# A change to a kernel

A Trainium2 kernel in raw Bass. Each change is traced through the code before it is run; then its result is given, and at the end why.

## The inputs

From the reference program:

~~~python
kernel_name = 'mk_vit_tower_postln_d4_tok_img768_r4_2fa9ba'
~~~

The reference program's inputs, by name, type and shape:

~~~text
x: float32 [64, 3, 96, 96]
L0_tok_W_proj: float32 [192, 768]
L0_tok_b_proj: float32 [192]
L0_attn_W_up: float32 [192, 576]
L0_attn_conv_w: float32 [288, 1, 4]
L0_attn_conv_b: float32 [288]
L0_attn_Wq: float32 [288, 288]
L0_attn_Wk: float32 [288, 288]
L0_attn_Wv: float32 [288, 288]
L0_attn_Wi: float32 [864, 8]
L0_attn_bi: float32 [8]
L0_attn_Wf: float32 [864, 8]
L0_attn_bf: float32 [8]
L0_attn_norm_w: float32 [288]
L0_attn_skip: float32 []
L0_attn_W_down: float32 [288, 192]
L0_ffn_w_in: float32 [1024, 192]
L0_ffn_g_in: float32 [192]
L0_ffn_w_out: float32 [192, 512]
L0_ffn_g_out: float32 [512]
L1_attn_w_qkv: float32 [576, 192]
L1_attn_b_qkv: float32 [576]
L1_attn_w_proj: float32 [192, 192]
L1_attn_b_proj: float32 [192]
L1_attn_projection: float32 [64, 16]
L1_ffn_ln1_g: float32 [192]
L1_ffn_ln1_b: float32 [192]
L1_ffn_qkv_w: float32 [192, 576]
L1_ffn_qkv_b: float32 [576]
L1_ffn_proj_w: float32 [192, 192]
L1_ffn_proj_b: float32 [192]
L1_ffn_ln2_g: float32 [192]
L1_ffn_ln2_b: float32 [192]
L1_ffn_gate_w: float32 [192, 8]
L1_ffn_w1: float32 [8, 192, 768]
L1_ffn_b1: float32 [8, 768]
L1_ffn_w2: float32 [8, 768, 192]
L1_ffn_b2: float32 [8, 192]
L2_attn_W_mem: float32 [192, 204]
L2_attn_conv_k: float32 [4, 1, 204]
L2_attn_W_q: float32 [192, 768]
L2_attn_theta_d_raw: float32 [1, 1, 12, 16, 4]
L2_attn_decay_slopes: float32 [12]
L2_attn_score_scale: float32 [12]
L2_attn_tanh_scale: float32 [12]
L2_attn_W_re: float32 [12, 16, 96]
L2_attn_W_im: float32 [12, 16, 96]
L2_attn_norm_scale: float32 [1, 1, 12, 16]
L2_attn_gate_W: float32 [192, 12]
L2_attn_gate_b: float32 [12]
L2_attn_skip_down_W: float32 [192, 48]
L2_attn_skip_up_W: float32 [48, 1152]
L2_attn_highway_scale: float32 [1, 1, 12, 1]
L2_attn_out_W: float32 [576, 192]
L2_ffn_gate_w: float32 [16, 192]
L2_ffn_shared_wg: float32 [2, 192, 768]
L2_ffn_shared_wu: float32 [2, 192, 768]
L2_ffn_shared_wd: float32 [2, 768, 192]
L2_ffn_wg: float32 [16, 192, 768]
L2_ffn_wu: float32 [16, 192, 768]
L2_ffn_wd: float32 [16, 768, 192]
L3_attn_w_in: float32 [576, 192]
L3_attn_w_out: float32 [192, 192]
L3_ffn_router_w: float32 [192, 8]
L3_ffn_wi: float32 [8, 192, 768]
L3_ffn_wo: float32 [8, 768, 192]
~~~

## The kernel

This version passes the check below. Parts that the changes do not touch are left out, as marked.

~~~python
from contextlib import ExitStack
import concourse.bass as bass
from concourse import mybir
F32 = mybir.dt.float32
BF16 = mybir.dt.bfloat16
ALU = mybir.AluOpType
ACT = mybir.ActivationFunctionType
AX = mybir.AxisListType.X
AXY = mybir.AxisListType.XY
D = 192
CH = 96
IMG = 36
# ... lines 13 to 15 left out
NP = NT // G
C = G * T
# ... lines 18 to 20 left out
BLOCK = 128
MAXB = 51
TOK = 64 * IMG
DEPTH = (TOK + BLOCK - 1) // BLOCK
WAY = 4
FF = 512
LAST = D + 2
# ... lines 28 to 37 left out
    def then(self, ins, sem=None):
# ... lines 39 to 52 left out
        self.psum, self.bank, self.cst = cst.get("psum"), 0, cst
        self.own, self.before = [], cst.get("semaphores", [])
# ... lines 55 to 177 left out
        ins = make(L.u)
# ... lines 179 to 217 left out
        py = S.ps([128, 4, 512])
# ... lines 219 to 251 left out
def clear_rows(sp, cst, half):
    shelves = cst["xs"].rearrange("(a p) n -> p a n", p=BLOCK)[:, half * 8 * DEPTH:(half + 1) * 8 * DEPTH + half]
    sp.dma_start(shelves, cst["zeros"][:].unsqueeze(1).broadcast_to([128, 8 * DEPTH + half, LAST])).then_inc(cst["clean"], 16)
def weights_mlstm(S, A):
    NH, DH, INNER, MC = 8, 36, 288, 3
# ... lines 257 to 298 left out
def stage_mlstm(nc, A, h, cst):
    NH, DH, INNER, MC = 8, 36, 288, 3
    QS = DH ** -0.5
    ident = cst["ident"]
    with Stage(nc, "ml", cst) as S:
# ... lines 304 to 307 left out
        wgx = S.sb("wgx", [128, 2, 128])
        wuv = S.sb("wuv", [128, 2, INNER])
        hT = S.sb("hT", [128, 2, 2, C])
# ... lines 311 to 313 left out
        xs = S.sb("xs", [128, MC, C])
# ... lines 315 to 331 left out
        bank = lambda b: S.psum[:, b, :]
        (s_w, s_fix, s_mean, s_wv, p_wuv, s_wuv, p_wg, c_wgm, p_wgx, s_gate, p_A, c_A, p_up, c_xm, c_z, c_conv, c_xs, c_sz, c_sk, g_y,
         p_v, c_v, g_f, g_e, g_l, g_line, g_i, g_m, g_t, g_r, p_q, c_q, p_k, c_k, p_t, c_thr, p_d, c_e, p_s, c_c,
         p_o, n_sum, c_sq, n_line, n_var, n_ln, n_root, c_hn, p_hn, y_line, c_y, p_y, c_add) = S.sems(
            *("w fix mean wv p_wuv wuv p_wg c_wgm p_wgx gate p_A c_A p_up c_xm c_z c_conv c_xs c_sz c_sk g_y "
              "p_v c_v g_f g_e g_l g_line g_i g_m g_t g_r p_q c_q p_k c_k p_t c_thr p_d c_e p_s c_c "
              "p_o n_sum c_sq n_line n_var n_ln n_root c_hn p_hn y_line c_y p_y c_add").split())
        def cols(u):
            return slice(u * T, u * T + T)
        def pair(b, n, rows=128):
            return bank(b)[0:rows, 0:n * C].rearrange("p (m n) -> p m n", n=C)
        def heads(b):
            return S.psum[0:T, b:b + G, 0:NH * 37].rearrange("p u (h n) -> p u h n", n=37)
        with nc.Block() as block:
            @block.sync
            def _(sp):
                S.arrived(sp, s_w)
                S.clear_before(sp)
                clear_rows(sp, cst, 0)
            @block.gpsimd
            def _(pool):
                def products(p):
                    pool.wait_ge(c_xs, MC * (p + 1))
                    pool.wait_ge(c_sz, p + 1)
                    if p >= 2:
                        pool.wait_ge(c_y, p - 1)
                    pool.tensor_tensor(scale[:, p % 2], sz[:], nw[:].unsqueeze(2).broadcast_to([128, MC, C]), ALU.mult)
                    pool.wait_ge(c_sk, p + 1)
                    pool.tensor_tensor(shift[:, p % 2], shift[:, p % 2], sz[:], ALU.mult).then_inc(g_y, 1)
                F = Chain(pool, s_fix)
                F.then(pool.memset(vs[:], 1.0))
                bits.constants(pool)
                for p in range(NP):
                    products(p)
                    if p in (5, 9):
                        rest.power(pool, p // 5 if p == 9 else 0)
                rest.power(pool, 2)
            @block.tensor
            def _(pe):
                def turn(p):
                    if p:
                        pe.wait_ge(c_v, p)
                    for k in range(2):
                        for u in range(G):
                            o = k * C + u * T
                            ins = pe.transpose(bank(0)[:, o:o + T], h[:, 2 * p + u, 64 * k:64 * k + 128], ident[0:T, 0:T])
                    ins.then_inc(p_A, 1)
                def up(p):
                    pe.wait_ge(c_A, p + 1)
                    if p:
                        pe.wait_ge(c_v, p)
                    def out(m):
                        b, half = ((0, 0), (0, 1), (1, 0), (2, 0), (4, 0), (4, 1))[m]
                        return bank(b)[:, half * C:half * C + C]
                    for m in range(2 * MC):
                        if p and m == 4:
                            pe.wait_ge(c_q, 2 * p - 1)
                            pe.wait_ge(g_i, p)
                        side = m in (2, 4, 5)
                        pe.matmul(out(m), wup[:, side, m * 128:(m + 1) * 128], hT[:, p % 2, side, :],
                                  start=m not in (1, 5), stop=False, skip_group_check=True)
                    for pair_of in ((0, 2), (1, 4), (3, 5)):
                        for side, m in enumerate(pair_of):
                            r = slice(64 - 64 * side, 128 - 64 * side)
                            ins = pe.matmul(out(m), wup[r, 1 - side, m * 128:(m + 1) * 128], hT[r, p % 2, 1 - side, :],
                                            start=False, stop=True, skip_group_check=True)
                            if m in (1, 2, 5):
                                ins.then_inc(p_up, 1)
                def values(p):
                    pe.wait_ge(c_xm, 2 * p + 2)
                    pe.wait_ge(c_z, 2 * p + 1)
                    for u in range(G):
                        if p:
                            pe.wait_ge(c_e, 4 * (p - 1) + u + 1)
                        pe.matmul(bank(u)[0:T, 0:INNER], hT[:, p % 2, u, cols(u)], wuv[:, u, :], start=True, stop=False)
                    for u in range(G):
                        r = slice(64 - 64 * u, 128 - 64 * u)
                        ins = pe.matmul(bank(u)[0:T, 0:INNER], hT[r, p % 2, 1 - u, cols(u)], wuv[r, 1 - u, :], start=False, stop=True)
                    ins.then_inc(p_v, 1)
                def project(p, w, b0, done, gate):
                    def out(m):
                        return bank(b0 + m // 2)[:, m % 2 * C:m % 2 * C + C]
# ... lines 414 to 430 stand in the diff
                    project(p, wq, 4, p_q, True)
                def keys(p):
                    if p:
                        pe.wait_ge(c_c, 4 * p)
                    project(p, wk, 6, p_k, False)
                def thresholds(p):
                    pe.wait_ge(g_t, p + 1)
                    for u in range(G):
                        ins = pe.transpose(bank(3)[0:T, u * NH:u * NH + NH], gf[:, 5, cols(u)], ident[0:NH, 0:NH])
                    ins.then_inc(p_t, 1)
                def scores(p):
                    pe.wait_ge(g_r, p + 1)
                    pe.wait_ge(g_m, 2 * p + 2)
                    pe.wait_ge(c_q, 2 * p + 2)
                    pe.wait_ge(c_k, 2 * p + 2)
                    pe.wait_ge(c_thr, p + 1)
                    if p:
                        pe.wait_ge(c_add, p)
                    if p == 4:
                        pe.wait_ge(bits.scaled, 1)
                    for u in range(G):
                        for a in range(2):
                            if p + 1 < NP:
                                pe.wait_ge(*((c_xm, 2 * p + 3 + a) if u == 0 else (c_z, 2 * p + 4)))
                            r = slice(64 * a, 64 * a + 64)
                            pe.matmul(bank(4 * u + a)[0:T, 0:4 * T], left[r, cols(u)], right[r, u].rearrange("p j n -> p (j n)"),
                                      start=True, stop=True).then_inc(p_d, 1)
                        if u == 0 and p + 1 < NP:
                            pe.wait_ge(c_z, 2 * p + 3)
                        for j in range(4):
                            for a in range(2):
                                r = slice(64 * a, 64 * a + 64)
                                ins = pe.matmul(bank(4 * u + 2 + a)[0:T, j * T:j * T + T], kT[r, j, cols(u)], qT[r, j, cols(u)],
# ... lines 464 to 469 stand in the diff
                            pe.wait_ge(c_c, 4 * p + 2 * u + a + 1)
                            if a == 0:
                                pe.wait_ge(c_c, 4 * p + 2)
                            for j in range(4):
# ... lines 474 to 480 stand in the diff
                        for m in range(MC):
                            at = (0, 128, INNER - 128)[m]
                            ins = pe.transpose(bank(2 + u)[:, m * T:m * T + T],
                                               hn[:, u].rearrange("p h n -> p (h n)")[:, at:at + 128], ident[0:T, 0:T])
                    ins.then_inc(p_hn, 1)
                def output(p):
                    pe.wait_ge(c_y, p + 1)
                    if p + 1 < NP:
                        pe.wait_ge(c_q, 2 * p + 4)
                    for u in range(G):
                        for k in range(MC):
                            r = slice(96 if k == MC - 1 else 0, 128)
                            ins = pe.matmul(bank(5)[0:T, u * D:u * D + D], y[r, k, cols(u)], wd[r, k, :], start=(k == 0), stop=(k == MC - 1))
                    ins.then_inc(p_y, 1)
                turn(0)
                pe.wait_ge(s_w, 1)
                up(0)
                for m in range(MC):
                    to = min((m + 1) * 128, INNER)
                    for k in range(8):
                        wT, w = (wqT, wgq) if k < 4 else (wkT, wgk)
                        pe.matmul(bank(3)[0:to - m * 128, m * 128:m * 128 + 128], wT[:, k % 4, m * 128:to], w[:, k % 4, :],
                                  start=(k == 0), stop=(k == 7))
                    for k in range(MC):
                        ins = pe.matmul(bank(5)[0:CH, m * 128:m * 128 + 128], wvT[:, k, m * CH:(m + 1) * CH], wgv[:, k, :],
                                        start=(k == 0), stop=(k == MC - 1))
                ins.then_inc(p_wg, 1)
                pe.wait_ge(s_wv, 1)
                for c in range(2):
                    for m in range(MC):
                        ins = pe.matmul(bank(6 + c)[:, 0:INNER], wupT[:, m, 64 * c:64 * c + 128], wv[:, m, :], start=(m == 0), stop=(m == MC - 1),
                                        skip_group_check=True)
                ins.then_inc(p_wuv, 1)
                pe.wait_ge(s_wuv, 1)
                values(0)
                pe.wait_ge(c_wgm, 1)
                for c in range(2):
                    for m in range(MC):
                        ins = pe.matmul(bank(6 + c)[:, INNER:INNER + 128], wupT[:, m, 64 * c:64 * c + 128], wgm[:, m, :],
                                        start=(m == 0), stop=(m == MC - 1))
# ... lines 521 to 526 stand in the diff
                up(1)
                for p in range(NP):
                    more = p + 1 < NP
                    scores(p)
                    if more:
                        values(p + 1)
# ... lines 533 to 541 stand in the diff
                    if p == 3:
                        pe.wait_ge(c_k, 2 * p + 4)
                        bits.totals(pe)
                    if more:
                        thresholds(p + 1)
                    if p + 2 < NP:
                        up(p + 2)
            @block.scalar
            def _(act):
                def turned(p):
                    act.wait_ge(p_A, p + 1)
                    act.copy(hT[:, p % 2], pair(0, 2)).then_inc(c_A, 1)
                def raised(p):
                    act.wait_ge(p_up, 3 * p + 2)
                    act.copy(xm[:, 0:2], pair(0, 2)).then_inc(c_xm, 1)
                    act.copy(xm[:, 2], bank(1)[:, 0:C]).then_inc(c_xm, 1)
                    act.wait_ge(p_up, 3 * p + 3)
                    act.copy(zr[:, 0], bank(2)[:, 0:C]).then_inc(c_z, 1)
                    act.copy(zr[:, 1:3], pair(4, 2)).then_inc(c_z, 1)
                def silu(p):
                    if p:
                        act.wait_ge(g_y, p)
                    for m in range(MC):
                        act.wait_ge(c_conv, MC * p + m + 1)
                        act.activation(xs[:, m], xc[:, m], ACT.Silu).then_inc(c_xs, 1)
                    act.wait_ge(c_z, 2 * p + 2)
                    act.activation(sz[:], zr[:], ACT.Silu).then_inc(c_sz, 1)
                    act.wait_ge(c_xs, MC * (p + 1))
                    if p >= 2:
                        act.wait_ge(c_y, p - 1)
                    act.activation(shift[:, p % 2], xs[:], ACT.Copy, scale=skip[:, 0:1]).then_inc(c_sk, 1)
                def decays(p):
                    for u in range(G):
                        for a in range(2):
                            i = 2 * u + a
                            act.wait_ge(p_d, 4 * p + i + 1)
                            if p:
                                act.wait_ge(c_c, 4 * (p - 1) + i + 1)
                            act.activation(dd[:, u, a], bank(4 * u + a)[0:T, 0:4 * T], ACT.Exp).then_inc(c_e, 1)
                def squares(p):
                    act.wait_ge(n_sum, p + 1)
                    act.activation(sq[:], heads(2)[:, :, :, 0:DH], ACT.Square).then_inc(c_sq, 1)
                def roots(p):
                    act.wait_ge(n_var, p + 1)
                    act.activation(sm[:, 4], sm[:, 3], ACT.Ln).then_inc(n_ln, 1)
                    act.wait_ge(n_ln, p + 1)
                    act.activation(sm[:, 4], sm[:, 4], ACT.Exp, scale=-0.5).then_inc(n_root, 1)
                def gates(p):
                    act.wait_ge(g_f, p + 1)
                    act.activation(gf[:, 1], gf[:, 1], ACT.Exp, scale=-1.0).then_inc(g_e, 1)
                    act.wait_ge(g_e, p + 1)
                    act.activation(gf[:, 1], gf[:, 1], ACT.Ln, bias=1.0).then_inc(g_l, 1)
                def queries(p):
                    act.wait_ge(g_i, p + 1)
                    for i in range(2):
                        act.wait_ge(p_q, 2 * p + i + 1)
                        act.copy(qT[:, 2 * i:2 * i + 2], pair(4 + i, 2, 128)).then_inc(c_q, 1)
                def thresholds(p):
                    act.wait_ge(p_t, p + 1)
                    if p:
                        act.wait_ge(n_var, p)
                    act.activation(thr[:].rearrange("p u h -> p (u h)"), bank(3)[0:T, 0:G * NH], ACT.Exp).then_inc(c_thr, 1)
                def spread_peaks(p):
                    act.wait_ge(g_m, 2 * p + 2)
                    for j in range(4):
                        ins = act.activation(right[:, :, j, :], gm[:].rearrange("p (u n) -> p u n", u=G), ACT.Identity, scale=pick[:, j:j + 1])
                    ins.then_inc(g_r, 1)
                turned(0)
                raised(0)
                silu(0)
                turned(1)
                act.preload_act_table_set(EXP_LN)
                gates(0)
                queries(0)
                spread_peaks(0)
                thresholds(0)
                raised(1)
                for p in range(NP):
                    more = p + 1 < NP
                    decays(p)
# ... lines 622 to 641 left out
            def _(dve):
# ... lines 643 to 659 left out
                def values(p):
                    dve.wait_ge(p_v, p + 1)
                    if p >= 2:
                        dve.wait_ge(p_o, p - 1)
# ... lines 664 to 686 left out
                def weigh(p):
                    for u in range(G):
                        dve.wait_ge(p_s, 2 * p + u + 1)
                        for a in range(2):
                            dve.wait_ge(c_e, 4 * p + 2 * u + a + 1)
                            dve.scalar_tensor_tensor(cc[:, u, a], bank(4 * u + 2 + a)[0:T, 0:4 * T], QS, dd[:, u, a],
                                                     ALU.mult, ALU.mult).then_inc(c_c, 1)
                def variances(p):
                    dve.wait_ge(p_o, p + 1)
# ... lines 696 to 755 left out
                dve.tensor_copy(wgx[:], S.psum[:, 6:8, INNER:INNER + 128]).then_inc(s_gate, 1)
# ... lines 757 to 807 left out
        self.bufs, self.bank, self.K = cst["ahead"]["bf"], S.psum[:, 7, :], None
# ... lines 809 to 871 left out
        bank = lambda b: S.psum[:, b, :]
# ... lines 873 to 1163 left out
    def __init__(self, S, h, groups, mv=None):
# ... lines 1165 to 1200 left out
def stage_performer(nc, A, h, cst):
    NH, DH, GR, M = 12, 16, 3, 64
    ident, same = cst["ident"], cst["same"]
    with Stage(nc, "pf", cst) as S:
        (wqk, wv, wo, proj) = cst["ahead"]["pf"]
        hT = S.sb("hT", [CH + 1, 2, 2, C])
# ... lines 1207 to 1216 left out
        bank = lambda b: S.psum[:, b, :]
        PO, BX, BY = 5, 6, 7
        (s_w, s_fix, s_half, p_A, c_A, p_q, c_q, p_k, c_k, p_v, c_v, p_fq, c_fq, p_fk, c_rl, c_fk, p_a, c_a,
         p_o, c_rd, c_o, p_y, c_y) = S.sems(
            *"w fix half p_A c_A p_q c_q p_k c_k p_v c_v p_fq c_fq p_fk c_rl c_fk p_a c_a p_o c_rd c_o p_y c_y".split())
        def cols(u):
            return slice(u * T, u * T + T)
        with nc.Block() as block:
# ... lines 1225 to 1231 left out
            def _(pool):
                F = Chain(pool, s_fix)
                F.then(pool.memset(hT[CH:CH + 1], 1.0))
# ... lines 1235 to 1240 left out
            def _(pe):
# ... lines 1242 to 1249 left out
                def project(p, b, m0):
                    for m in range(2):
                        for k in range(2):
                            n = CH + k
                            ins = pe.matmul(bank(b)[0:CH, m * C:m * C + C], wqk[0:n, k, (m0 + m) * CH:(m0 + m + 1) * CH],
                                            hT[0:n, p % 2, k, :], start=(k == 0), stop=(k == 1))
# ... lines 1256 to 1265 left out
                def values(p):
                    pe.wait_ge(c_q, p + 1)
                    for u in range(G):
                        for k in range(2):
                            n = CH + k
                            ins = pe.matmul(bank(BY)[0:T, u * D:u * D + D], hT[0:n, p % 2, k, cols(u)], wv[0:n, k, :],
                                            start=(k == 0), stop=(k == 1))
                    ins.then_inc(p_v, 1)
                def features(p, x, done):
                    for m in range(2):
                        for j in range(GR):
                            r = slice(32 * j, 32 * j + 32)
                            ins = pe.matmul(bank(j)[:, m * C:m * C + C], proj[r, :], x[r, m, :], start=(m == 0), stop=True,
                                            skip_group_check=True)
# ... lines 1280 to 1289 left out
                def products(t):
# ... lines 1291 to 1295 left out
                    for m in range(2):
                        for j in range(GR):
                            for e in range(2):
                                r = slice(64 * e, 64 * e + 64)
                                ins = pe.matmul(bank(2 * m + e)[0:T, j * T:j * T + T], fk[r, p % 2, j, m, cols(u)],
                                                fq[r, p % 2, j, m, cols(u)], start=(j == 0), stop=True, skip_group_check=True)
                        ins.then_inc(p_a, 1)
                def attend(t):
# ... lines 1304 to 1307 left out
                    for i in range(4):
                        pe.wait_ge(c_a, 4 * t + i + 1)
                        m, e = i // 2, i % 2
                        for total in range(2):
                            o = 2 * T * total + m * T
                            for j in range(GR):
                                w = half[:, e, :] if total else vz[:, p % 2, u, 3 * m + j, e, :]
                                ins = pe.matmul(bank(PO)[32 * j:32 * j + 32, o:o + T], w, aa[:, t % 2, i, j, :],
                                                start=(i == 0 and total == 0), stop=(e == 1), skip_group_check=True)
                    ins.then_inc(p_o, 1)
# ... lines 1318 to 1358 left out
            def _(act):
                def turned(p):
# ... lines 1361 to 1363 left out
                    act.copy(hT[0:CH, p % 2], bank(BX)[0:CH, 0:2 * C].rearrange("p (k n) -> p k n", k=2)).then_inc(c_A, 1)
# ... lines 1365 to 1374 left out
                def values(p):
                    act.wait_ge(p_v, p + 1)
                    if p >= 2:
                        act.wait_ge(p_o, 2 * (p - 1))
# ... lines 1379 to 1409 left out
            def _(dve):
# ... lines 1411 to 1417 left out
                def masked(t):
                    if t >= 2:
                        dve.wait_ge(p_o, t - 1)
# ... lines 1421 to 1424 left out
                def shares(t):
                    p, u = t // G, t % G
                    dve.wait_ge(p_o, t + 1)
# ... lines 1428 to 1473 left out
        ins = dve.bn_stats(self.st[:, t, :], self.src[:, t, :])
# ... lines 1475 to 1506 left out
def stage_attention(nc, A, h, cst):
    NH, DH, GR = 12, 16, 3
    ident, smask, side = cst["ident"], cst["smask"], cst["side"]
    with Stage(nc, "at", cst) as S:
# ... lines 1511 to 1513 left out
        hT = S.sb("hT", [CH + 1, 2, 2, C])
# ... lines 1515 to 1525 left out
        after = Rest(S, side, [(0, 8), (8, 16), (16, 20), (20, 22)], cst["mv"])
        bank = lambda b: S.psum[:, b, :]
        SC, TR, PO, BX, BY = (0, 1, 2), (3, 4), 5, 6, 7
        (s_w, s_fix, s_ready, s_line, s_var, s_root, s_r2, s_xn, p_A, c_A, p_q, c_q, p_k, c_k, p_v, c_v, p_s, c_mx, c_sub, c_e,
         p_t, c_t, p_o, c_rd, c_o, p_y, c_y) = S.sems(
            *"w fix ready line var root r2 xn p_A c_A p_q c_q p_k c_k p_v c_v p_s c_mx c_sub c_e p_t c_t p_o c_rd c_o p_y c_y".split())
        def cols(u):
            return slice(u * T, u * T + T)
        with nc.Block() as block:
# ... lines 1535 to 1539 left out
            def _(pool):
# ... lines 1541 to 1543 left out
                F.then(pool.memset(hT[CH:CH + 1], 1.0))
# ... lines 1545 to 1554 left out
            def _(pe):
# ... lines 1556 to 1566 left out
                def project(p, b, w, m, m0):
                    for k in range(2):
                        n = CH + k
                        ins = pe.matmul(bank(b)[0:CH, m * C:m * C + C], w[0:n, k, (m0 + m) * CH:(m0 + m + 1) * CH],
                                        hT[0:n, p % 2, k, :], start=(k == 0), stop=(k == 1))
# ... lines 1572 to 1585 left out
                def values(p):
                    pe.wait_ge(c_q, p + 1)
                    for u in range(G):
                        for k in range(2):
                            n = CH + k
                            ins = pe.matmul(bank(BY)[0:T, u * D:u * D + D], hT[0:n, p % 2, k, cols(u)], wv[0:n, k, :],
                                            start=(k == 0), stop=(k == 1))
                    ins.then_inc(p_v, 1)
                def scores(t):
# ... lines 1595 to 1597 left out
                    for j in range(GR):
                        if t:
                            pe.wait_ge(c_sub, GR * (t - 1) + j + 1)
                        pe.matmul(bank(SC[j])[0:T, 0:4 * T], identb[:], maskb[:], start=True, stop=False, skip_group_check=True)
                    for m in range(2):
                        for e in range(2):
                            for j in range(GR):
                                r = slice(32 * j, 32 * j + 32)
                                o = (2 * m + e) * T
                                ins = pe.matmul(bank(SC[j])[0:T, o:o + T], q[r, p % 2, m, cols(u)], kz[r, p % 2, m, e, cols(u)],
                                                start=False, stop=True, skip_group_check=True)
                    ins.then_inc(p_s, 1)
                def transposes(t, which):
                    pe.wait_ge(c_e, GR * t + GR)
# ... lines 1612 to 1617 left out
                def attend(t):
# ... lines 1619 to 1622 left out
                    for i in range(4):
                        pe.wait_ge(c_t, 4 * t + i + 1)
                        m, e = i // 2, i % 2
                        for total in range(2):
                            o = 2 * T * total + m * T
                            for j in range(GR):
                                w = half[:, e, :] if total else vz[:, p % 2, u, 3 * m + j, e, :]
                                ins = pe.matmul(bank(PO)[32 * j:32 * j + 32, o:o + T], w, pT[:, t % 2, i, j, :],
                                                start=(i == 0 and total == 0), stop=(e == 1), skip_group_check=True)
                    ins.then_inc(p_o, 1)
# ... lines 1633 to 1681 left out
            def _(act):
                def turned(p):
                    act.wait_ge(p_A, p + 1)
                    for k in range(2):
                        ins = act.activation(hT[0:CH, p % 2, k, :], bank(BX)[0:CH, k * C:k * C + C], ACT.Identity,
# ... lines 1687 to 1700 left out
                def turned_p(t, which):
                    for i in which:
                        act.wait_ge(p_t, 4 * t + i + 1)
                        if t >= 2:
                            act.wait_ge(p_o, t - 1)
                        act.copy(pT[:, t % 2, i], bank(TR[i % 2])[0:T, 0:GR * T].rearrange("p (j n) -> p j n", j=GR)).then_inc(c_t, 1)
                def exps(t):
                    for j in range(GR):
                        act.wait_ge(c_sub, GR * t + j + 1)
                        act.activation(pp[:, t % 2, j], pp[:, t % 2, j], ACT.Exp).then_inc(c_e, 1)
# ... lines 1711 to 1732 left out
            def _(dve):
# ... lines 1734 to 1750 left out
                def shares(t):
                    p, u = t // G, t % G
                    dve.wait_ge(p_o, t + 1)
# ... lines 1754 to 1816 left out
def send_rows(pool, cst, rows, TOP, tiles):
    for t in tiles:
        n = own(t)
        for c in range(TOP):
            at = bass.IndirectOffsetOnAxis(ap=cst["spots"][0:n, t, c:c + 1], axis=0)
            pool.indirect_dma_start(out=cst["xs"], out_offset=at, in_=rows[0:n, t, :], in_offset=None).then_inc(cst["sent"], 16)
# ... lines 1823 to 1851 left out
def make_route(kind):
# ... lines 1853 to 1856 left out
    def stage_route(nc, A, h, cst):
# ... lines 1858 to 1863 left out
        with Stage(nc, "rt_" + kind, cst) as S:
# ... lines 1865 to 1867 left out
            hT = S.sb("hT", [128, 2, 2, C])
# ... lines 1869 to 1873 left out
            both = S.sb("both", [T, NT, E]) if TOP == 2 else chose[:, :, 0]
# ... lines 1875 to 1885 left out
            (s_z, p_T, c_T, p_l, c_lo, c_m, p_m, c_slot, v, c_all, p_n, c_nb, p_e, c_d, c_e) = S.sems(
                *"z p_T c_T p_l c_lo c_m p_m c_slot v c_all p_n c_nb p_e c_d c_e".split())
            def turned(p):
                if kind == "swiglu":
                    return xT[:, :, p * C:(p + 1) * C]
                return hT[:, p % 2]
            with nc.Block() as block:
# ... lines 1893 to 1904 left out
                def _(pe):
# ... lines 1906 to 1915 left out
                    def logits(p):
# ... lines 1917 to 1921 left out
                        for u in range(G):
                            o, cols = (2 * p + u - groups[g][0]) * E, slice(u * T, (u + 1) * T)
# ... lines 1924 to 1952 left out
                def powers(act, g):
                    a, b = groups[g]
                    act.wait_ge(c_d, g + 1)
                    act.activation(lo[:, a:b, 0:E], lo[:, a:b, 0:E], ACT.Exp).then_inc(c_e, 1)
                @block.scalar
                def _(act):
# ... lines 1959 to 1973 left out
                    if gelu:
                        act.wait_ge(c_d, 1)
                        act.activation(sc[:, 1, :], sc[:, 0, :], ACT.Exp).then_inc(c_e, 1)
# ... lines 1977 to 1980 left out
                def _(dve):
# ... lines 1982 to 1986 left out
                    def sums(p):
                        at = slice(2 * p, 2 * p + 2)
# ... lines 1989 to 2012 left out
                    def place_rows(g):
                        a, b = groups[g]
                        n = b - a
                        if not gelu:
                            dve.wait_ge(c_e, g + 1)
# ... lines 2018 to 2050 left out
                    if gelu:
                        dve.wait_ge(c_e, 1)
# ... lines 2053 to 2124 left out
def make_blocks(kind):
# ... lines 2126 to 2137 left out
    def stage_blocks(nc, A, h, cst):
        ident, owner, place = cst["ident"], cst["owner"], cst["place"]
        shelves = cst["xs"].rearrange("(b p) n -> b p n", p=BLOCK)
# ... lines 2141 to 2144 left out
        with Stage(nc, "bl_" + kind, cst) as S:
# ... lines 2146 to 2171 left out
            s_all, s_w2, p_T, c_T, s_up, s_silu, s_hid, s_dn, c_y, c_line, c_var, g_root, c_z, c_to = S.sems(
# ... lines 2173 to 2179 left out
            with nc.Block() as block:
# ... lines 2181 to 2212 left out
                def _(pool):
# ... lines 2214 to 2217 left out
                    def scatter(n):
                        x, k = n % KY, n % KT
                        pool.wait_ge(c_z if last else c_y, n + 1)
# ... lines 2221 to 2237 left out
                def _(pe):
# ... lines 2239 to 2248 left out
                    def rise_wide(n):
# ... lines 2250 to 2252 left out
                        for j in range(HALF):
# ... lines 2254 to 2257 left out
                            for i, pair in enumerate(tiles_of_half(j)):
                                for side, (part, m) in enumerate(pair):
                                    o = part * HID + m * 128
                                    pe.matmul(up_tile(n, j, i, side), w[:, o:o + 128], xt[:, n % 2, side, :],
                                              start=(i == 0), stop=False, skip_group_check=True)
                    def rise_narrow(n):
                        w = w1[:, n % DEEP]
                        for j in range(HALF):
                            for i in range(3):
                                o = UP + (3 * j + i) * 128
                                for side in range(2):
                                    r = slice(64 - 64 * side, 128 - 64 * side)
                                    ins = pe.matmul(up_tile(n, j, i, side), w[r, o:o + 128], xt[r, n % 2, 1 - side, :],
                                                    start=False, stop=True, skip_group_check=True)
# ... lines 2272 to 2333 left out
                def _(dve):
# ... lines 2335 to 2390 left out
                    def level(n):
                        x = n % KEPT
                        dve.wait_ge(g_root, n + 1)
                        dve.tensor_scalar(y[:, x], y[:, x], mv[:, x, 0:1], rt[:, x:x + 1], ALU.subtract, ALU.mult).then_inc(c_z, 1)
# ... lines 2395 to 2428 left out
def stage_shared(nc, A, h, cst):
# ... lines 2430 to 2435 left out
    wg, iota, before, ones, upto, steps = [cst[k] for k in ("wgswiglu", "iota", "earlier", "ones", "upto", "steps")]
    with Stage(nc, "shared", cst) as S:
# ... lines 2438 to 2447 left out
        both = S.sb("both", [T, NT, E])
# ... lines 2449 to 2460 left out
        s_up, s_silu, s_hid, s_dn, s_acc, p_T, c_TA, c_TD, s_line, c_lo, c_m, c_slot, c_all, c_nb, c_d, c_e = S.sems(
            *"up silu hid dn acc p_T c_TA c_TD line c_lo c_m c_slot c_all c_nb c_d c_e".split())
# ... lines 2463 to 2470 left out
        with nc.Block() as block:
# ... lines 2472 to 2488 left out
            def _(pe):
# ... lines 2490 to 2497 left out
                def rise(n):
                    x, cols = n // NC, slice(n % NC * W, n % NC * W + W)
# ... lines 2500 to 2502 left out
                    for j in range(3):
                        if n:
                            pe.wait_ge(s_hid, (n - 1) * 3 + j + 1)
                        for i in range(2):
                            for part in range(2):
                                o = part * HID + (2 * j + i) * 128
                                pe.matmul(up[j][:, part * 2 + i, :], w[:, o:o + 128], xT[:, part, cols],
                                          start=(i == 0), stop=False, skip_group_check=True)
                    for j in range(3):
                        for i in range(2):
                            m = 2 * HID + (2 * j + i) * 128
                            for part in range(2):
                                r = slice(64 - 64 * part, 128 - 64 * part)
                                ins = pe.matmul(up[j][:, part * 2 + i, :], w[r, m:m + 128], xT[r, 1 - part, cols],
                                                start=False, stop=True, skip_group_check=True)
                        ins.then_inc(s_up, 1)
                def logits(p, n):
                    for u in range(G):
                        cols = slice(p * C + u * T, p * C + u * T + T)
                        for k in range(2):
                            pe.matmul(spare(n, 0, T, ASK + u * E, ASK + u * E + E), xT[:, k, cols], wg[:, k, :],
                                      start=(k == 0), stop=(k == 1), skip_group_check=True)
                def ranks(p, n):
                    pe.wait_ge(c_m, p + 1)
                    got = spare(n, 1, T, RANK, RANK + 2 * E)
                    pe.matmul(got, before[:], both[:, 2 * p:2 * p + 2], start=True, stop=False, skip_group_check=True)
                    pe.matmul(got, ones[:], base[:, 2 * p:2 * p + 2], start=False, stop=True, skip_group_check=True)
                def fall(n):
# ... lines 2531 to 2539 left out
                    if n == COUNT:
                        pe.wait_ge(c_all, 1)
                        pe.matmul(spare(n, 0, E, ASK, ASK + 1), base[:, NT, :], ones[:, 0:1], start=True, stop=True, skip_group_check=True)
                    if n == BASES:
                        pe.wait_ge(c_nb, 1)
                        pe.matmul(spare(n, 0, 128, ASK, ASK + 3 * E), nbT[:], upto[0:E, :, 0:E], start=True, stop=True, skip_group_check=True)
                    pe.wait_ge(s_hid, n * 3 + 3)
                    for u in range(G):
                        for k in range(KC):
                            ins = pe.matmul(dn[:, b, u, 0:D], hid[:, b, k, u * BLOCK:(u + 1) * BLOCK], w2[x][:, k, :],
                                            start=(k == 0), stop=(k == KC - 1), skip_group_check=True)
# ... lines 2551 to 2561 left out
            def _(act):
# ... lines 2563 to 2565 left out
                for n in range(N * NC):
# ... lines 2567 to 2571 left out
                    if n == GATES:
                        act.wait_ge(c_d, 1)
                        act.activation(lo[:], lo[:], ACT.Exp).then_inc(c_e, 1)
            @block.vector
            def _(dve):
# ... lines 2577 to 2639 left out
                def gates_found():
                    dve.wait_ge(c_e, 1)
# ... lines 2642 to 2675 left out
def weights_spectral(S, A):
# ... lines 2677 to 2698 left out
    gate = A["sp_wg"].rearrange("(k p) n -> p k n", p=CH)
    return bufs, [
        (wm[:], A["sp_wm"].rearrange("(k p) n -> p k n", p=CH)), (ck[:], bcast(A["sp_ck"], CH)), (ssc[:], bcast(A["sp_ss"], CH)),
        (wj[0:CH, 0, :, NM:ND], gate), (wj[CH:CH + 1, 0, 1, :], A["sp_gb"]),
# ... lines 2703 to 2709 left out
class SpectralWeights:
# ... lines 2711 to 2722 left out
    def step(self, dve, i):
# ... lines 2724 to 2769 left out
        elif i < self.STEPS:
            (r, g), v = ((64, 0), (0, 1))[(i - 11) // 2], (i - 11) % 2
            rows = slice(r, r + LAT)
# ... lines 2773 to 2775 left out
def stage_spectral(nc, A, h, cst):
# ... lines 2777 to 2781 left out
    with Stage(nc, "sp", cst) as S:
# ... lines 2783 to 2801 left out
        bank = lambda b: S.psum[:, b, :]
        banks = lambda b: S.psum[0:T, b:b + 2, 0:HF]
        (s_fix, p_A, c_A, g_s, p_z, c_z, z_line, c_th, c_lp, c_pw, c_tanh, p_x, c_x,
         p_q, c_q, g_phi, g_kw, v_kv, c_abs, c_sin, c_cos, v_cx, p_cs, c_mul, c_cs, g_add, f_line, v_ov, p_oT, c_oT,
         p_yg, c_sg, p_yv, c_yv, p_y, c_y) = S.sems(
            *("fix p_A c_A g_s p_z c_z z_line c_th c_lp c_pw c_tanh p_x c_x "
              "p_q c_q g_phi g_kw v_kv c_abs c_sin c_cos v_cx p_cs c_mul c_cs g_add f_line v_ov p_oT c_oT "
              "p_yg c_sg p_yv c_yv p_y c_y").split())
        def cols(u):
            return slice(u * T, u * T + T)
# ... lines 2812 to 2815 left out
        with nc.Block() as block:
# ... lines 2817 to 2880 left out
            def _(pe):
# ... lines 2882 to 2890 left out
                def keys(p):
# ... lines 2892 to 2894 left out
                    for u in range(G):
                        for s in range(4):
                            for k in range(2):
                                n = CH + 1 if (s, k) == (0, 1) else CH
                                w = NM if s else ND
                                ins = pe.matmul(bank(0)[0:T, u * ND:u * ND + w], hs[0:n, p % 2, s, k, cols(u)], wj[0:n, s, k, 0:w],
                                                start=(s == 0 and k == 0), stop=(s == 3 and k == 1), skip_group_check=True)
# ... lines 2902 to 2934 left out
                def turn_back(p):
                    pe.wait_ge(v_ov, p + 1)
                    pe.wait_ge(c_mul, 4 * p + 4)
                    if p + 1 < NP:
                        pe.wait_ge(c_z, p + 2)
                    for u in range(G):
                        for i in range(3):
                            ins = pe.transpose(bank((7, 0)[u])[:, i * T:i * T + T],
                                               ov[:, u, 4 * i:4 * i + 4].rearrange("p h r n -> p (h r n)"), ident[0:T, 0:T])
                    ins.then_inc(p_oT, 1)
# ... lines 2945 to 2974 left out
                for p in range(NP):
# ... lines 2976 to 2983 left out
                    turn_back(p)
# ... lines 2985 to 2992 left out
            def _(act):
# ... lines 2994 to 2998 left out
                def keys(p):
# ... lines 3000 to 3002 left out
                    act.copy(zs[:], bank(0)[0:T, 0:G * ND].rearrange("p (u n) -> p u n", u=G)).then_inc(c_z, 1)
# ... lines 3004 to 3078 left out
            def _(dve):
# ... lines 3080 to 3084 left out
                def keys(p):
                    dve.wait_ge(c_z, p + 1)
# ... lines 3087 to 3185 left out
def stage_quantised(nc, A, h, cst):
    NH, DH, GR, HT = 12, 16, 3, NT * T
    ident, side = cst["ident"], cst["side"]
    hT = cst["xT"][0:CH]
    with Stage(nc, "qa", cst) as S:
# ... lines 3191 to 3225 left out
        bank = lambda b: S.psum[:, b, :]
        (s_w, s_fix, s_line, s_max, p_mx, v_top, p_all, s_ready, s_tm, p_A, c_A, p_q, c_q, p_k, c_k, p_v, c_v, a_z, c_z, g_line, g_v, p_s, c_s,
         c_int, v_mx, g_sub, c_exp, v_sum, v_rp, p_vb, c_vb0, c_vb1, g_p0, g_p1, a_r, p_t, c_t0, c_t1, p_o, c_o, a_h, g_h,
         a_c, c_cT, p_y, c_y, a_y, v_y, g_r, s_st, a_root, a_n, a_q, c_b, p_T, v_h, v_nr) = S.sems(
            *("w fix line max p_mx v_top p_all ready tm p_A c_A p_q c_q p_k c_k p_v c_v a_z c_z g_line g_v p_s c_s "
              "c_int v_mx g_sub c_exp v_sum v_rp p_vb c_vb0 c_vb1 g_p0 g_p1 a_r p_t c_t0 c_t1 p_o c_o a_h g_h "
# ... lines 3232 to 3234 left out
        def pair(p):
            return slice(p * C, p * C + C)
# ... lines 3237 to 3248 left out
        with nc.Block() as block:
# ... lines 3250 to 3258 left out
            def _(pool):
# ... lines 3260 to 3276 left out
                for p in range(NP + 1):
# ... lines 3278 to 3280 left out
                    if p:
                        pool.wait_ge(a_h, p)
                        pool.tensor_scalar(hT[:, :, pair(p - 1)], hT[:, :, pair(p - 1)], ROUND, sc[0:CH, H_:H_ + 1], ALU.subtract,
                                           ALU.mult).then_inc(g_h, 1)
                pool.wait_ge(g_h, NP)
                for p in range(NP):
                    pool.wait_ge(v_y, p + 1)
                    pool.tensor_tensor(yf[:, :, pair(p)], yf[:, :, pair(p)], hT[:, :, pair(p)], ALU.add).then_inc(g_r, 1)
# ... lines 3289 to 3295 left out
            def _(pe):
# ... lines 3297 to 3305 left out
                def project(p, first, m0, made, freed):
                    if p >= 2:
                        pe.wait_ge(freed, p - 1)
                    for m in range(2):
                        for c in range(2):
                            o = (m0 + m) * CH
                            ins = pe.matmul(bank(first + p % 2)[0:CH, m * C:m * C + C], wi[:, c, o:o + CH], hT[:, c, pair(p)],
                                            start=(c == 0), stop=(c == 1))
                    ins.then_inc(made, 1)
                def values(p):
                    if p >= 2:
                        pe.wait_ge(c_v, p - 1)
                    for u in range(G):
                        o = p * C + u * T
                        for c in range(2):
                            ins = pe.matmul(bank(6 + p % 2)[0:T, u * D:u * D + D], hT[:, c, o:o + T], wi[:, c, 2 * D:3 * D],
                                            start=(c == 0), stop=(c == 1))
                    ins.then_inc(p_v, 1)
                def scores(t):
                    p, u, b = t // G, t % G, GR * (t % 2)
                    pe.wait_ge(c_z, 3 * p + 3)
                    if t >= 2:
                        pe.wait_ge(c_s, t - 1)
                    for m in range(2):
                        for i in range(3):
                            for j in range(GR):
                                r = slice(32 * j, 32 * j + 32)
                                o = u * T + i * IMG
                                ins = pe.matmul(bank(b + j)[0:T, 2 * m * IMG:2 * (m + 1) * IMG], q3[r, p % 2, m, u, i * T:(i + 1) * T],
                                                kz[r, p % 2, m, :, o:o + IMG], start=(i == 0), stop=(i == 2), skip_group_check=True)
# ... lines 3336 to 3358 left out
                def attend(t):
# ... lines 3360 to 3370 left out
                    ins.then_inc(p_o, 1)
# ... lines 3372 to 3380 left out
                def turn_back(p):
                    pe.wait_ge(a_q, p + 1)
                    if p >= 2:
                        pe.wait_ge(c_b, p - 1)
                    for u in range(G):
                        for m in range(2):
                            o = p * C + u * T
                            ins = pe.transpose(bank(4 + p % 2)[0:T, u * D + m * CH:u * D + (m + 1) * CH], yf[:, m, o:o + T],
                                               ident[0:CH, 0:CH])
                    ins.then_inc(p_T, 1)
# ... lines 3391 to 3430 left out
                for p in range(NP):
                    turn_back(p)
            @block.scalar
            def _(act):
                def turned(p):
                    act.wait_ge(p_A, p + 1)
                    act.copy(hT[:, :, pair(p)], per_m(bank(p % 2)[0:CH, 0:2 * C])).then_inc(c_A, 1)
# ... lines 3438 to 3462 left out
                def lifted(p):
# ... lines 3464 to 3466 left out
                    scaled(hT[:, :, pair(p)], H_, a_h)
                def turned_p(p):
                    t = G * p + 1
                    act.wait_ge(p_t, t + 1)
                    if p >= 2:
                        act.wait_ge(p_o, t - 3)
                    act.activation(pT[:, t % 4].rearrange("p i n -> p (i n)"), bank(t % 4)[0:T, 0:4 * T], ACT.Identity,
                                   bias=rnd[0:T, 1:2]).then_inc(c_t[1], 1)
                def attended(p):
                    act.wait_ge(p_o, G * p + 2)
# ... lines 3477 to 3548 left out
            def _(dve):
# ... lines 3550 to 3576 left out
                def whole(p):
# ... lines 3578 to 3581 left out
                    dve.tensor_scalar(own, q[:, :, pair(p)].rearrange("p m (a n) -> p m a n", n=IMG), ROUND, None,
                                      ALU.subtract).then_inc(c_z, 1)
                    for e in range(2):
                        dve.tensor_scalar(kz[:, p % 2, :, e, :], k[:, :, pair(p)], ROUND, kmask[:, e:e + 1], ALU.subtract,
                                          ALU.mult).then_inc(c_z, 1)
# ... lines 3587 to 3600 left out
                def turned_p(p):
                    t = G * p
                    dve.wait_ge(p_t, t + 1)
                    if p >= 2:
                        dve.wait_ge(p_o, t - 3)
# ... lines 3606 to 3781 left out
def tower(nc, A, out, h_in=None):
    cst = {}
    with Stage(nc, "tower", cst) as S:
# ... lines 3785 to 3790 left out
        cst["psum"] = S.ctx.enter_context(nc.psum_tensor("psum", [128, 8, 512], F32))
        cst["wide"] = S.sb("side", [128, NT, D])
        cst["side"] = cst["wide"][0:T]
        cst["xs"] = nc.dram_tensor("rows_in", ((16 * DEPTH + 1) * BLOCK, LAST), F32, kind="Internal").ap()
        cst["both"] = nc.dram_tensor("rows_shared", (TOK, D), F32, kind="Internal").ap()
# ... lines 3796 to 3842 left out
def layout(I):
# ... lines 3844 to 3921 left out
    def packed(*parts):
# ... lines 3923 to 3930 left out
        tail = np.concatenate([s[:, r].reshape(len(s), 64, -1) for s, r in zip(sides[::-1], (slice(0, 64), slice(128, 192)))], 1)
# ... lines 3932 to 3958 left out
    for k in range(12):
        g, e = k // 2, k % 2
        top, low = (0, 64) if g % 2 == 0 else (64, 0)
        for v in range(2):
            c, s = slice(64 * e, 64 * e + 48), slice(48 * v, 48 * v + 48)
# ... lines 3964 to 4002 left out
~~~

## The check

Each version is built for the chip and then run in the instruction-level simulator with its race detector on. The run must end, and the outputs must be finite and agree with the reference within bounds. A version can fail by a data race, a semaphore race, a deadlock, NaN or inf, wrong values, a read of memory that it has not written, or a refusal by the build. The simulator fills memory that was never written with NaN and refuses most reads of bytes that still belong to an earlier tile.

## Change 1, to the kernel above

~~~diff
--- before.py
+++ after.py
@@ -414,17 +414,18 @@
                     for m in range(4):
                         for k in range(2):
                             pe.wait_ge(c_xs, MC * p + k + 1)
-                            pe.matmul(out(m), w[:, k, m * 128:(m + 1) * 128], xs[:, k, :], start=(m % 2 == 0 and k == 0), stop=False,
-                                      skip_group_check=True)
-                        if gate and m == 0:
-                            pe.matmul(out(0), wgx[:, 0, :], hT[:, p % 2, 0, :], start=False, stop=False, skip_group_check=True)
-                            pe.matmul(out(0), wgx[64:128, 1, :], hT[64:128, p % 2, 1, :], start=False, stop=False, skip_group_check=True)
+                            pe.matmul(out(m), w[:, k, m * 128:(m + 1) * 128], xs[:, k, :],
+                                      start=(m % 2 == 0 and k == 0 and not (gate and m == 0)), stop=False, skip_group_check=True)
                     pe.wait_ge(c_xs, MC * (p + 1))
                     for m in (0, 2, 1, 3):
                         r = slice(32 * (m // 2), 32 * (m // 2) + 32)
                         ins = pe.matmul(out(m), w[r, 2, m * 128:(m + 1) * 128], xs[r, 2, :], start=False, stop=True, skip_group_check=True)
                         if m % 2:
                             ins.then_inc(done, 1)
+                def gates_of_input(p, k):
+                    pe.wait_ge(*((c_e, 4 * p) if p else (c_z, 2)))
+                    r = slice(64 * k, 128)
+                    pe.matmul(bank(4)[:, 0:C], wgx[r, k, :], hT[r, p % 2, k, :], start=(k == 0), stop=False, skip_group_check=True)
                 def queries(p):
                     if p:
                         pe.wait_ge(c_e, 4 * p)
@@ -464,6 +465,7 @@
                                                 start=(j == 0), stop=True, skip_group_check=True)
                         ins.then_inc(p_s, 1)
                 def attend(p):
+                    more = p + 1 < NP
                     pe.wait_ge(c_v, p + 1)
                     for u in range(G):
                         for a in range(2):
@@ -474,7 +476,11 @@
                                 hd = 2 * j + a
                                 ins = pe.matmul(bank(2 + u)[0:T, hd * 37:hd * 37 + 37], cc[:, u, a, j * T:j * T + T], vs[:, p % 2, u, hd, :],
                                                 start=(a == 0 and j == 0), stop=True, skip_group_check=True)
-                    ins.then_inc(p_o, 1)
+                            if (u, a) == (1, 1):
+                                ins.then_inc(p_o, 1)
+                            if more and u == 0 and a == 1:
+                                gates_of_input(p + 1, 0)
+                                gates_of_input(p + 1, 1)
                 def turn_back(p):
                     pe.wait_ge(c_hn, p + 1)
                     for u in range(G):
@@ -521,6 +527,8 @@
                 ins.then_inc(p_wgx, 1)
                 turn(1)
                 pe.wait_ge(s_gate, 1)
+                gates_of_input(0, 0)
+                gates_of_input(0, 1)
                 queries(0)
                 keys(0)
                 thresholds(0)
@@ -533,9 +541,9 @@
                     attend(p)
                     if more:
                         queries(p + 1)
-                    turn_back(p)
                     if p + 2 < NP:
                         turn(p + 2)
+                    turn_back(p)
                     if more:
                         keys(p + 1)
                     output(p)
~~~

### Trace

1. Hunks in order.
 - `project`: the two `wgx` matmuls into `out(0)` are removed. `start` gains `not (gate and m == 0)`. PSUM bank 4 or 6 plus the next bank.
 - New `gates_of_input(p, k)`: waits on `c_e` or `c_z`, writes `bank(4)[:, 0:C]`, reads `wgx` and `hT[.., p % 2, k]`.
 - `attend`: defines `more`. The `p_o` increment moves under `(u, a) == (1, 1)`. Two gate matmuls for p+1 follow u=0, a=1.
 - Start-up: `gates_of_input(0, 0)` and `(0, 1)` come after `s_gate`, before `queries(0)`.
 - Main loop: `turn(p + 2)` moves ahead of `turn_back(p)`.

2. Accumulation in bank 4. For queries b0=4: m=0,1 lie in bank 4 and m=2,3 in bank 5. Gate k=0 has `start=True` on 128 output partitions. By the Trainium skill's PSUM page that clears the written bits of the whole 2 KiB bank in all four quadrants, then sets those of columns 0:C. Gate k=1 adds. In `project`, m=0, k=0 now has start False and adds to the set columns; k=1 adds. For m=1, start is False as before: columns C:2C have clear bits, so k=0 overwrites stale decay data and k=1 adds. For m=2, k=0, `start` is still True, so bank 5 is cleared. No second start in bank 4 wipes the gate sum. For keys `gate` is False, so m=0 and m=2 start banks 6 and 7 as before. Same terms, new order, so only fp32 rounding can change.

3. Operands. k=0 gives `r = slice(0, 128)`, k=1 gives `slice(64, 128)`. These are the removed rows: `wgx[:, 0, :]` with `hT[:, p % 2, 0, :]`, and `wgx[64:128, 1, :]` with `hT[64:128, p % 2, 1, :]`. Both operands start on the same partition, and the 2T columns stay inside one bank. Legal.

4. Does anything write bank 4 between the gate pair and `queries(p+1)`? `attend(p)` for u=1 writes `bank(2 + u)`, bank 3. Nothing else on PE is issued between them. u=0 wrote bank 2, and its group is complete at a=1. Banks 2 and 3 keep their start pattern `(a == 0 and j == 0)`. The partial sum survives.

5. Is bank 4 free when the gate pair starts? Before it, bank 4 held up(p+1) m=4,5, read into `zr` with `c_z` reaching 2p+4; `scores(p)` waits on exactly `c_z, 2*p+4` for u=1 before overwriting. Then u=1, a=0 puts decay inputs in bank 4, read by `decays(p)` at i=2, which makes `c_e` 4p+3; i=3 makes 4p+4. The gate call for p+1 waits `c_e >= 4(p+1)`.
 - p=0: the call for 1 waits for 4, all of decays(0).
 - p=4: the call for 5 waits for 20, all of decays(4).
 - Last p=NP-1: `more` is False, so no call, and no queries follow.
 The readers of the previous query result are older: `scores(p)` waits `c_q >= 2p+2`, and `queries` on ACT waits `g_i`. Bank 4 is clear of both engines.

6. Start-up. `gates_of_input(0, k)` waits `c_z >= 2`: `raised(0)` increments at `zr[:, 0]` and again at `zr[:, 1:3]`, the read of bank 4. `wgx` is written by the DVE copy that increments `s_gate`; PE waits for 1 directly before the calls. `hT[:, 0]` was ready since `up(0)` waited `c_A >= 1`, and `turn(1)` leads to `hT[:, 1]`, the other half. Ordered.

7. `hT` for the early gates: gates for p+1 read half (p+1)%2. `up(p+1)`, issued earlier, waited `c_A >= p+2`. The next overwrite of that half is turned(p+3), behind `turn(p+3)` on PE, an iteration later. No race.

8. Could the wait inside `attend` hang? `c_e = 4p+4` needs `p_d = 4p+4`, incremented in `scores(p)` already issued, and old `c_c` counts up to 4p. ACT starts its iteration with `decays(p)`. None needs the rest of `attend(p)`.

9. `p_o`: at (1,1), `ins` is the j=3 matmul of that pass, the one that carried it before. One increment per p, the gate matmuls do not take it, and PE matmuls complete in order.

10. Moved `turn(p+2)`. It writes bank 0 after `c_v >= p+2`, when DVE has read values(p+1) from banks 0 and 1. Bank 0's decay data was already gone: `values(p+1)` waits on `c_e`. `turn_back` uses banks 2 and 3, `keys` 6 and 7, `output` 5. ACT then writes `hT[:, p % 2]`, possibly earlier than before. Its readers are up(p), values(p) and the gates for p, all issued on PE before the transposes whose `p_A` releases the copy. Clean.

11. Is there a cycle through `c_v`? PE now waits for values(p+1) before issuing `turn_back(p)`, which gives `p_hn`. A hang would need DVE to put values(p+1) after a wait on `p_hn` of p. The DVE main loop is left out. The printed `values` waits only `p_v` and `p_o >= p-1`; for index p+1 that is `p_o >= p`. values(p+1) likely comes ahead of `variances(p)`, which waits `p_o >= p+1`. This is an inference rather than a closing line. `p_v` for p+1 is raised before `attend(p)`.

12. Would ACT block? Its turned(p+2) now gets `p_A` earlier, which only relaxes it. `queries(p+1)` stays ahead of `turn_back`, so `c_q` and the `p_q` to `g_i` path are unchanged. `up(p+2)` still waits `c_A >= p+3`. For the last two p neither version turns.

13. Row tiles: a 64-row matmul near a 128-row one in bank 4 existed before, in the removed pair followed by m=1. The tiles share rows 64:128, so they are not the disjoint concurrent tiles that the Trainium skill's PSUM page warns about.

14. Weighing. The riskiest new access is the gate start in bank 4 in the middle of `attend`, closed by `pe.wait_ge(*((c_e, 4 * p) if p else (c_z, 2)))`. The remaining doubt is the unseen DVE order against `c_v` before `turn_back`, where a hang would arise. The printed waits point the other way, so a pass is forecast.

Verdict before the run: it passes the check (chance of passing: 88 in 100).

### Result

The version passed the check. It also gave the right result on a Trainium2 chip.

## Why change 1 passed

A near version failed with a data race:

~~~text
PsumBankConflict: PSUM bank conflict (core 0): PE WRITE(psum) and the earlier Activation READ(psum) both use PSUM bank 4, partitions 0-31, and nothing orders them: the earlier instruction is Activation instruction #5 and engine PE is only synchronized with Activation instructions through #4.
Prior Instruction I-2132 : ACT TensorCopy out=[dt.float32@ml_zr_set+216:[[648, 128], [1, 432]]] in=[dt.float32@psum_set+2048:[[4096, 128], [1, 432]]]  update:S[ml_c_z]++1
[cut]
~~~

From that version to this one:

~~~diff
--- before.py
+++ after.py
@@ -424,6 +424,5 @@
                             ins.then_inc(done, 1)
                 def gates_of_input(p, k):
-                    if p:
-                        pe.wait_ge(c_e, 4 * p)
+                    pe.wait_ge(*((c_e, 4 * p) if p else (c_z, 2)))
                     r = slice(64 * k, 128)
                     pe.matmul(bank(4)[:, 0:C], wgx[r, k, :], hT[r, p % 2, k, :], start=(k == 0), stop=False, skip_group_check=True)
~~~

The riskiest place is the first gate pair. The removed matmuls ran inside `project`, behind `pe.wait_ge(c_xs, MC * p + k + 1)`. ACT issues the Silu activations into `xs` of `silu(0)` after `raised(0)`, so that wait also covered the read of bank 4. `gates_of_input(0, 0)` now starts bank 4 before any `c_xs` wait.

The near version guarded only `if p:`. PE's newest ACT wait for p=0 was then `c_z >= 1` in `values(0)`. ACT's instructions run: `hT` copy, two `xm` copies, `zr[:, 0]` (#4), `zr[:, 1:3]` (#5). The message says exactly that: PE is synchronized through #4, and #5, I-2132, reads bank 4 and updates `ml_c_z`. In this version `(c_z, 2)` waits for #5.

For later p, `c_e >= 4 * p` covers the decays that read bank 4 in the previous pair. The sum survives too: only gate k=0 starts bank 4, and `not (gate and m == 0)` removes the second start. The deciding rule, that two engines' accesses to one bank and quadrant need an order even when both are legal alone, is in the message and in the Trainium skill's PSUM page.

The trace in hindsight. The forecast was right. Steps 5 and 6 decided it: step 6 named `c_z >= 2` as the read of `zr[:, 1:3]` in bank 4, the very order that the near version lacked. It did not say that the old place was covered by the `c_xs` waits. Step 2 closed the accumulation risk. Step 11 rested on the left-out DVE loop and said so; the pass settles that the moved `turn(p + 2)` closes no cycle through `c_v`. The chip run also gave the right result.

To carry over. When a matmul that starts a PSUM bank is moved ahead of the waits it used to follow, check the first trip separately: find the last read of that bank by another engine and the exact semaphore count that covers it, since a neighbouring wait may stop one increment short.
